# Merging the key-bias parts into one two-row matmul, and fixing the schedule knobs of the block kernel

A Trainium2 kernel in raw Bass, reviewed for correctness before it was run.

## The reference

~~~python
import numpy as np
import jax
import jax.numpy as jnp
def _softmax(x, axis=-1):
    return jax.nn.softmax(x, axis=axis)
def _gelu(x):
    return jax.nn.gelu(x, approximate=True)
def _silu(x):
    return jax.nn.silu(x)
def _sigmoid(x):
    return jax.nn.sigmoid(x)
def _layernorm(x, axis=-1, eps=1e-05):
    m = jnp.mean(x, axis=axis, keepdims=True)
    v = jnp.var(x, axis=axis, keepdims=True)
    return (x - m) / jnp.sqrt(v + eps)
def _scatter_add(tgt, idx, src, axis=0):
    return tgt.at[idx].add(src)
def _segment_sum(src, seg, n):
    return jax.ops.segment_sum(src, seg, n)
kernel_name = 'mk_seq_postln_d1_jaxref_r4_91b065'
def setup_inputs(seed: int=0):
    np.random.seed(seed)
    _w = jnp.asarray
    def _L0_attn_setup():
        import jax, jax.numpy as jnp
        import numpy as np
        EMBED_DIM = 256
        NUM_HEADS = 16
        HEAD_DIM = EMBED_DIM // NUM_HEADS
        def _feature_map(x):
            return jax.nn.elu(x) + 1.0
        def _split_heads(x, bsz, seq_len):
            return x.reshape(bsz, seq_len, NUM_HEADS, HEAD_DIM).transpose(0, 2, 1, 3)
        key = jax.random.key(seed)
        ks = jax.random.split(key, 9)
        s = 0.02
        E = EMBED_DIM
        return {'hidden_states': jax.random.normal(ks[0], (4, 1024, E), dtype=jnp.float32), 'Wq': jax.random.normal(ks[1], (E, E), dtype=jnp.float32) * s, 'bq': jnp.zeros((E,), dtype=jnp.float32), 'Wk': jax.random.normal(ks[2], (E, E), dtype=jnp.float32) * s, 'bk': jnp.zeros((E,), dtype=jnp.float32), 'Wv': jax.random.normal(ks[3], (E, E), dtype=jnp.float32) * s, 'bv': jnp.zeros((E,), dtype=jnp.float32), 'Wo': jax.random.normal(ks[4], (E, E), dtype=jnp.float32) * s, 'bo': jnp.zeros((E,), dtype=jnp.float32)}
    _L0_attn_in = _L0_attn_setup()
    def _L0_ffn_setup():
        import jax, jax.numpy as jnp
        import numpy as np
        LN_EPS = 1e-05
        def layer_norm(x, g, b):
            mu = jnp.mean(x, axis=-1, keepdims=True)
            var = jnp.mean(jnp.square(x - mu), axis=-1, keepdims=True)
            return (x - mu) * jax.lax.rsqrt(var + LN_EPS) * g + b
        def ternary_quant(w):
            scale = 1.0 / jnp.clip(jnp.mean(jnp.abs(w)), 1e-05)
            wq = jnp.clip(jnp.round(w * scale), -1.0, 1.0) / scale
            return w + jax.lax.stop_gradient(wq - w)
        key = jax.random.key(seed)
        ks = jax.random.split(key, 3)
        dim, hidden = (256, 1024)
        B, S = (8, 256)
        x = jax.random.normal(ks[0], (B, S, dim), dtype=jnp.float32)
        w1 = jax.random.normal(ks[1], (hidden, dim), dtype=jnp.float32) * 0.02
        w2 = jax.random.normal(ks[2], (dim, hidden), dtype=jnp.float32) * 0.02
        return {'x': x, 'ln1_g': jnp.ones((dim,), jnp.float32), 'ln1_b': jnp.zeros((dim,), jnp.float32), 'w1': w1, 'b1': jnp.zeros((hidden,), jnp.float32), 'ln2_g': jnp.ones((hidden,), jnp.float32), 'ln2_b': jnp.zeros((hidden,), jnp.float32), 'w2': w2, 'b2': jnp.zeros((dim,), jnp.float32)}
    _L0_ffn_in = _L0_ffn_setup()
    _d = {'L0_attn_hidden_states': _L0_attn_in['hidden_states'], 'L0_attn_Wq': _L0_attn_in['Wq'], 'L0_attn_bq': _L0_attn_in['bq'], 'L0_attn_Wk': _L0_attn_in['Wk'], 'L0_attn_bk': _L0_attn_in['bk'], 'L0_attn_Wv': _L0_attn_in['Wv'], 'L0_attn_bv': _L0_attn_in['bv'], 'L0_attn_Wo': _L0_attn_in['Wo'], 'L0_attn_bo': _L0_attn_in['bo'], 'L0_ffn_ln1_g': _L0_ffn_in['ln1_g'], 'L0_ffn_ln1_b': _L0_ffn_in['ln1_b'], 'L0_ffn_w1': _L0_ffn_in['w1'], 'L0_ffn_b1': _L0_ffn_in['b1'], 'L0_ffn_ln2_g': _L0_ffn_in['ln2_g'], 'L0_ffn_ln2_b': _L0_ffn_in['ln2_b'], 'L0_ffn_w2': _L0_ffn_in['w2'], 'L0_ffn_b2': _L0_ffn_in['b2']}
    _x0 = _d['L0_attn_hidden_states']
    _d['L0_attn_hidden_states'] = jax.random.normal(jax.random.fold_in(jax.random.key(seed), 1), (8, 1024, 256), dtype=_x0.dtype)
    del _x0
    return _d
def reference(L0_attn_hidden_states, L0_attn_Wq, L0_attn_bq, L0_attn_Wk, L0_attn_bk, L0_attn_Wv, L0_attn_bv, L0_attn_Wo, L0_attn_bo, L0_ffn_ln1_g, L0_ffn_ln1_b, L0_ffn_w1, L0_ffn_b1, L0_ffn_ln2_g, L0_ffn_ln2_b, L0_ffn_w2, L0_ffn_b2):
    def _L0_attn_ref(hidden_states, Wq, bq, Wk, bk, Wv, bv, Wo, bo):
        import jax, jax.numpy as jnp
        import numpy as np
        EMBED_DIM = 256
        NUM_HEADS = 16
        HEAD_DIM = EMBED_DIM // NUM_HEADS
        def _feature_map(x):
            return jax.nn.elu(x) + 1.0
        def _split_heads(x, bsz, seq_len):
            return x.reshape(bsz, seq_len, NUM_HEADS, HEAD_DIM).transpose(0, 2, 1, 3)
        bsz, tgt_len, _ = hidden_states.shape
        q = _feature_map(hidden_states @ Wq.T + bq)
        k = _feature_map(hidden_states @ Wk.T + bk)
        v = hidden_states @ Wv.T + bv
        q = _split_heads(q, bsz, tgt_len)
        k = _split_heads(k, bsz, tgt_len)
        v = _split_heads(v, bsz, tgt_len)
        KV = jnp.einsum('bhsd,bhsm->bhmd', k, v)
        Z = 1.0 / (jnp.einsum('bhsd,bhd->bhs', q, k.sum(axis=2)) + 1e-06)
        attn = jnp.einsum('bhsd,bhmd,bhs->bshm', q, KV, Z)
        attn = attn.reshape(bsz, tgt_len, EMBED_DIM)
        return attn @ Wo.T + bo
    def _L0_ffn_ref(x, ln1_g, ln1_b, w1, b1, ln2_g, ln2_b, w2, b2):
        import jax, jax.numpy as jnp
        import numpy as np
        LN_EPS = 1e-05
        def layer_norm(x, g, b):
            mu = jnp.mean(x, axis=-1, keepdims=True)
            var = jnp.mean(jnp.square(x - mu), axis=-1, keepdims=True)
            return (x - mu) * jax.lax.rsqrt(var + LN_EPS) * g + b
        def ternary_quant(w):
            scale = 1.0 / jnp.clip(jnp.mean(jnp.abs(w)), 1e-05)
            wq = jnp.clip(jnp.round(w * scale), -1.0, 1.0) / scale
            return w + jax.lax.stop_gradient(wq - w)
        h = layer_norm(x, ln1_g, ln1_b)
        h = jnp.einsum('bsd,hd->bsh', h, ternary_quant(w1)) + b1
        h = jax.nn.gelu(h, approximate=False)
        h = layer_norm(h, ln2_g, ln2_b)
        out = jnp.einsum('bsh,dh->bsd', h, ternary_quant(w2)) + b2
        return out
    x = L0_attn_hidden_states
    x = _layernorm(x + _L0_attn_ref(x, L0_attn_Wq, L0_attn_bq, L0_attn_Wk, L0_attn_bk, L0_attn_Wv, L0_attn_bv, L0_attn_Wo, L0_attn_bo), axis=-1)
    x = _layernorm(x + _L0_ffn_ref(x, L0_ffn_ln1_g, L0_ffn_ln1_b, L0_ffn_w1, L0_ffn_b1, L0_ffn_ln2_g, L0_ffn_ln2_b, L0_ffn_w2, L0_ffn_b2), axis=-1)
    return x
_drawn_inputs = setup_inputs
def setup_inputs(seed=0):
    import zlib
    import numpy as np
    out = dict(_drawn_inputs(seed))
    spreads = {'L0_attn_bq': (0.0, 2.0),
     'L0_attn_bk': (0.0, 2.0),
     'L0_attn_bv': (0.0, 0.267),
     'L0_attn_bo': (0.0, 0.1),
     'L0_ffn_ln1_g': (1.0, 0.2),
     'L0_ffn_ln1_b': (0.0, 0.1),
     'L0_ffn_b1': (0.0, 0.1),
     'L0_ffn_ln2_g': (1.0, 0.2),
     'L0_ffn_ln2_b': (0.0, 0.1),
     'L0_ffn_b2': (0.0, 0.1)}
    factors = {'L0_attn_Wq': 32.133, 'L0_attn_Wk': 22.407, 'L0_attn_Wv': 8.0}
    for name, (base, spread) in spreads.items():
        noise = np.random.default_rng([zlib.crc32(name.encode()), seed]).standard_normal(out[name].shape)
        drawn = base * np.exp(spread * noise) if base else spread * noise
        out[name] = jnp.asarray(drawn.astype(out[name].dtype))
    for name, factor in factors.items():
        out[name] = (out[name] * factor).astype(out[name].dtype)
    return out
~~~

## The kernel before

This version passed the check below.

Parts that the change does not touch are left out, as marked.

~~~python
from contextlib import ExitStack
import concourse.bass as bass
from concourse import mybir
F32 = mybir.dt.float32
F32R = mybir.dt.float32r
ALU = mybir.AluOpType
ACT = mybir.ActivationFunctionType
AX = mybir.AxisListType
P = 128
ATTN_EPS = 1e-6
LN_EPS = 1e-5
SCALE_FLOOR = 1e-5
class Uses:
    def __init__(self, first, bank, banks):
        self.first, self.bank, self.banks, self.k = first, bank, banks, 0
    def take(self):
        k = self.k
        self.k += 1
        return self.first + k, (self.bank + k) % self.banks
class Half:
    def __init__(self, n, lap=0):
        self.n, self.lap, self.par = n, lap, n % 2
# ... lines 23 to 26 left out
def block_kernel(nc, x, Wq, bq, Wk, bk, Wv, bv, Wo, bo, ln1_g, ln1_b, w1, b1, ln2_g, ln2_b, w2, b2, out):
    B, S, E = x.shape
    HID = w1.shape[0]
    HEADS = 16
    HD = E // HEADS
    TOK = 512
    NH = B * S // TOK
    NT = TOK // P
    EC = E // P
    HC = HID // P
    HB = P // HD
    AW = P + HB
    VW = P + 4
    assert S == 2 * TOK and EC == 2 and HC == 8 and NT == 4 and NH % 2 == 0 and NH >= 6
    T_PRO, M_PRO, F_PRO = 17, 2 * NT, 2 * EC
    T_AT, M_AT, F_AT = [T_PRO], [M_PRO], [F_PRO]
# ... lines 43 to 47 left out
    T_PER, M_PER, F_PER = T_AT[3] - T_AT[2], M_AT[3] - M_AT[2], F_AT[3] - F_AT[2]
# ... lines 49 to 60 left out
    with ExitStack() as ctx:
        def sb(name, shape, dt=F32):
            return ctx.enter_context(nc.sbuf_tensor(name, shape, dt))
        def sem(name):
            return ctx.enter_context(nc.semaphore(name))
        T = [ctx.enter_context(nc.psum_tensor(f"T{i}", [P, 512], F32)) for i in range(3)]
        M = [ctx.enter_context(nc.psum_tensor(f"M{i}", [P, 512], F32)) for i in range(2)]
        F = [ctx.enter_context(nc.psum_tensor(f"F{i}", [P, 512], F32)) for i in range(2)]
        state = ctx.enter_context(nc.psum_tensor("state", [P, 512], F32))
        ident = sb("ident", [P, P])
        ones = sb("ones", [P, P])
        ones_r = sb("ones_r", [1, P], F32R)
        head_mask = sb("head_mask", [P, HB, HD])
        minus_half = sb("minus_half", [P, 2 * NT])
        wq_hi = sb("wq_hi", [P, EC, E], F32R)
        wq_lo = sb("wq_lo", [P, EC, E], F32R)
        wkv_hi = sb("wkv_hi", [P, EC, 2 * E], F32R)
        wkv_lo = sb("wkv_lo", [P, EC, 2 * E], F32R)
        wo_hi = sb("wo_hi", [P, EC, E], F32R)
        wo_lo = sb("wo_lo", [P, EC, E], F32R)
        w1_t = sb("w1_t", [P, EC, HID], F32R)
        w2_t = sb("w2_t", [P, HC, E], F32R)
        VEC = {"bq": (0, EC), "g1": (EC, EC), "c1": (2 * EC, EC), "b1": (3 * EC, HC),
               "g2": (3 * EC + HC, HC), "c2": (3 * EC + 2 * HC, HC)}
        NV = 3 * EC + 3 * HC
        vec = sb("vec", [P, NV])
        bq_plus_1 = sb("bq_plus_1", [P, EC])
        minus_bq = sb("minus_bq", [P, EC])
        gc2 = sb("gc2", [P, HC, 2])
        gc2_hi = sb("gc2_hi", [P, HC, 2], F32R)
        gc2_lo = sb("gc2_lo", [P, HC, 2], F32R)
        c1_parts = sb("c1_parts", [P, EC, 2], F32R)
        b1_lo = sb("b1_lo", [P, HC])
        bk_hi = sb("bk_hi", [1, E], F32R)
        bk_lo = sb("bk_lo", [1, E], F32R)
        bv_all = sb("bv_all", [P, E])
        bo_all = sb("bo_all", [P, E])
        b2_all = sb("b2_all", [P, E])
        b1_all = sb("b1_all", [P, HC])
        ce_rows = sb("ce_rows", [2, E])
        pick = sb("pick", [2, 2, P])
        c_all = sb("c_all", [P, E])
        e_all = sb("e_all", [P, E])
        abs_part = sb("abs_part", [P, 2, HC])
# ... lines 105 to 149 left out
        mean_r1 = sb("mean_r1", [P, NT])
        shift1 = sb("shift1", [P, NT])
        mean_r3 = sb("mean_r3", [P, NT])
        shift3 = sb("shift3", [P, NT])
        minus_ones = sb("minus_ones", [P, NT])
        table = sb("table", [P, 2])
        unused = sb("unused", [P, 4])
        pool_unused = sb("pool_unused", [P, 1])
        w_raw = [y1, z, attn, y2[:, 0]]
        vec_rows, bk_row = attn[0:NV, 2, 0:P], attn[0:1, 3, :]
        w1_raw, w2_raw = g[:, 0:4, :], g[:, 4:8, :]
        x_loaded = [sem("x_loaded_0"), sem("x_loaded_1")]
        w_loaded = [sem(f"w_loaded_{i}") for i in range(4)]
        ffn_loaded = [sem("w1_loaded"), sem("w2_loaded")]
        vec_loaded = sem("vec_loaded")
        rows_loaded = sem("rows_loaded")
        setup_made = sem("setup_made")
        prep = sem("prep")
        consts_made = sem("consts_made")
# ... lines 169 to 205 left out
        def load_vectors(eng, vectors):
            for name, v in vectors:
                at, n = VEC[name]
                eng.dma_start(vec_rows[at:at + n, :], v.rearrange("(c p) -> c p", p=P)).then_inc(vec_loaded, 16)
        block = ctx.enter_context(nc.Block())
        @block.sync
        def _(sp):
            def load_x(h):
                sp.dma_start(x_in[:, h.par], x_v[:, h.at(1)]).then_inc(x_loaded[h.par], 16)
            def load_w(i, w):
                sp.dma_start(w_raw[i][:, 0:EC, :], w.rearrange("(c p) e -> p c e", p=P)).then_inc(w_loaded[i], 16)
            load_w(0, Wq)
            load_x(Half(0))
            load_w(1, Wk)
            load_w(2, Wv)
            load_vectors(sp, (("b1", b1), ("g2", ln2_g), ("c2", ln2_b)))
            sp.dma_start(bk_row, bk.rearrange("(a e) -> a e", a=1)).then_inc(rows_loaded, 16)
            for dst, v in ((bv_all, bv), (bo_all, bo), (b2_all, b2)):
                sp.dma_start(dst[:], v.rearrange("(a e) -> a e", a=1).to_broadcast([P, E])).then_inc(rows_loaded, 16)
            sp.dma_start(w1_raw.rearrange("p a (b e) -> p (a b) e", e=E),
                         w1.rearrange("(j p) e -> p j e", p=P)).then_inc(ffn_loaded[0], 16)
            sp.dma_start(w2_raw.rearrange("p (c a) e -> p c (a e)", c=EC),
                         w2.rearrange("(c p) h -> p c h", p=P)).then_inc(ffn_loaded[1], 16)
            load_x(Half(1))
            load_w(3, Wo)
            for n in (0, 1):
                sp.wait_ge(t_filled, X_TURNED[n])
                sp.wait_ge(x_bo_made, n + 1)
                load_x(Half(n + 2))
            def half(h):
                if h.n + 4 < NH:
                    sp.wait_ge(t_filled, T_AT[h.n] + 2 * T_PER * h.lap)
                    sp.wait_ge(x_bo_made, h.at(1, 3))
                    load_x(h.ahead(4))
                if h.n >= 2:
                    store(h.ahead(-2))
            def store(h):
                sp.wait_ge(out_made, h.at(NT, NT))
                sp.dma_start(out_v[:, h.at(1)], y2[:, h.par]).then_inc(out_free[h.par], 16)
            half(Half(0))
            half(Half(1))
# ... lines 247 to 253 left out
            for par in (0, 1):
                sp.wait_ge(out_free[par], 16 * (NH // 2 + 1))
        @block.gpsimd
        def _(pool):
            pool.memset(ident[:], 0.0).then_inc(setup_made, 1)
            pool.memset(head_mask[:], 1.0).then_inc(setup_made, 1)
            pool.wait_ge(setup_made, 2)
# ... lines 261 to 358 left out
        def _(pe):
            def turn(tu, tiles):
                u, bank = tu.take()
                after(pe, t_drained, u - 2)
                for at, src in tiles:
                    mm = pe.transpose(T[bank][:, at * P:at * P + P], src, ident[:])
                mm.then_inc(t_filled, 1)
            def turn_x(h, tu):
                pe.wait_ge(x_loaded[h.par], 16 * (h.n // 2 + 1) + 16 * h.lap)
                for c in range(EC):
                    turn(tu, [(t, x_in[:, h.par, t, c * P:c * P + P]) for t in range(NT)])
            def project_q(h, c, fu):
                _, bank = fu.take()
                if h.n >= 3:
# ... lines 373 to 381 left out
                mm.then_inc(f_filled, 1)
            def project_kv(t, mu):
                u, bank = mu.take()
                after(pe, m_drained, u - 1)
                k = 0
                for ec in range(EC):
                    for xt, w in ((xt_hi, wkv_hi), (xt_lo, wkv_hi), (xt_hi, wkv_lo)):
                        pe.matmul(M[bank][:], xt[:, ec, t * P:t * P + P], w[:, ec], start=(k == 0), stop=False)
                        k += 1
                pe.matmul(M[bank][:, 0:E], ones_r[:], bk_hi[:], start=False, stop=False)
                pe.matmul(M[bank][:, 0:E], ones_r[:], bk_lo[:], start=False, stop=True).then_inc(m_filled, 1)
            def sum_state(h, kv_drained):
                if h.par == 0 and h.n >= 2:
                    pe.wait_ge(kv_made, (h.n // 2) * 2 * EC + 2 * EC * h.lap)
                pe.wait_ge(m_drained, kv_drained)
                for t in range(NT):
                    for c in range(EC):
                        first = h.par == 0 and t == 0
                        last = h.par == 1 and t == NT - 1
                        mm = pe.matmul(state[:, c * AW:c * AW + P + 1], k_sb[:, t, c * P:c * P + P],
# ... lines 402 to 405 left out
            def attend(h, t, tu):
# ... lines 407 to 409 left out
                u, bank = tu.take()
                pe.wait_ge(t_drained, u - 2)
                for c in range(EC):
                    mm = pe.matmul(T[bank][:, c * AW:c * AW + AW], q_t[:, h.par, c, t * P:t * P + P],
                                   kv[:, c], start=True, stop=True)
                mm.then_inc(t_filled, 1)
            def project_o(t, mu):
                u, bank = mu.take()
                pe.wait_ge(m_drained, u - 1)
                k = 0
                for ec in range(EC):
                    for a, w in ((at_hi, wo_hi), (at_lo, wo_hi), (at_hi, wo_lo)):
                        mm = pe.matmul(M[bank][:, 0:E], a[:, ec, t * P:t * P + P], w[:, ec],
                                       start=(k == 0), stop=(k == 3 * EC - 1))
                        k += 1
                mm.then_inc(m_filled, 1)
            def turn_gelu(h, part, t, tu):
                pe.wait_ge(gelu_made, h.at(HC, part * 4 + 4))
# ... lines 428 to 491 left out
            project_kv(0, mu)
            pe.wait_ge(prep, PREP_TERN1)
            turn_w1(0, tu)
            project_kv(1, mu)
# ... lines 496 to 498 left out
            turn_x(Half(2), tu)
            pe.wait_ge(prep, PREP_TERN2)
            u, bank = tu.take()
            pe.wait_ge(t_drained, u - 2)
            for j in range(HC):
                for ec in range(EC):
                    mm = pe.matmul(T[bank][:, 2 * j:2 * j + 2], w1_t[:, ec, j * P:j * P + P], c1_parts[:, ec],
                                   start=(ec == 0), stop=(ec == EC - 1))
            mm.then_inc(t_filled, 1)
            sum_state(Half(1), 2 * NT)
            assert tu.k == T_PRO and mu.k == M_PRO and fu.k == F_PRO
            def w2_times_rows(tu):
                u, bank = tu.take()
                pe.wait_ge(t_drained, u)
                for j in range(HC):
                    for part in (gc2_hi, gc2_lo):
                        mm = pe.matmul(T[bank][0:2, 0:E], part[:, j], w2_t[:, j],
                                       start=(j == 0 and part is gc2_hi), stop=(j == HC - 1 and part is gc2_lo))
                mm.then_inc(t_filled, 1)
            def spread_rows(tu):
                u, bank = tu.take()
                pe.wait_ge(t_drained, u)
                for i in range(2):
                    mm = pe.matmul(T[bank][:, i * E:i * E + E], pick[:, i], ce_rows[:], start=True, stop=True)
                mm.then_inc(t_filled, 1)
            def half(h):
                tu, mu, fu = t_uses(h), m_uses(h), f_uses(h)
                near, late = h.n < NH - 2, h.n >= 1
                if near:
                    pe.wait_ge(t_drained, tu.first - (NT if late else 0))
                    project_q(h.ahead(2), 0, fu)
                if h.n >= 2 and F2P == 0:
                    feed_2(h.ahead(-2), NT - 1, mu)
                attend(h, 0, tu)
                attend(h, 1, tu)
                if h.n >= 2 and F2P == 1:
                    feed_2(h.ahead(-2), NT - 1, mu)
                if near and KV0 == 0:
                    project_kv(0, mu)
                attend(h, 2, tu)
                attend(h, 3, tu)
                attn_drained = tu.first + tu.k
                if near and Q1 == 0:
                    project_q(h.ahead(2), 1, fu)
                if near and KV0 == 1:
                    project_kv(0, mu)
                pe.wait_ge(t_drained, attn_drained)
                for c in range(EC):
                    turn(tu, [(t, attn[:, t, c * P:c * P + P]) for t in range(NT)])
                a_turned = tu.first + tu.k
                if near:
                    project_kv(1, mu)
                    if Q1 == 1:
                        project_q(h.ahead(2), 1, fu)
                if late:
                    turn_gelu(h.ahead(-1), 1, 0, tu)
                else:
                    pe.wait_ge(prep, PREP_TERN2)
                    turn_w2(0, tu)
                pe.wait_ge(t_drained, a_turned)
                for t in range(NT):
                    project_o(t, mu)
                for t in range(1, NT):
# ... lines 562 to 568 left out
                    kv_drained = mu.first + mu.k
                pe.wait_ge(z_made, h.at(NT, NT))
                for c in range(EC):
                    turn(tu, [(t, z[:, t, c * P:c * P + P]) for t in range(NT)])
                h_turned = tu.first + tu.k
                if late:
                    feed_2(h.ahead(-1), 0, mu)
                else:
                    w2_times_rows(tu)
                if near and STATE_AFTER < 0:
                    sum_state(h.ahead(2), kv_drained)
                pe.wait_ge(t_drained, h_turned)
                for j in range(HC):
                    feed_1(h, j, fu)
                    if near and j == STATE_AFTER:
                        sum_state(h.ahead(2), kv_drained)
                    if late and j in FEED_2_AFTER:
                        feed_2(h.ahead(-1), 1 + FEED_2_AFTER.index(j), mu)
                    if h.n == 0 and j == 1:
                        spread_rows(tu)
                    if j == TURN_X_AFTER and h.n < NH - 3:
                        turn_x(h.ahead(3), tu)
                    if j >= 4:
                        turn_gelu(h, 0, j - 4, tu)
            half(Half(0))
            half(Half(1))
            with pe.Fori(0, LAPS) as lap:
                half(Half(2, lap))
                half(Half(3, lap))
            for n in TAIL:
# ... lines 599 to 606 left out
        def _(act):
            def hi_parts(sem_made, dst, tu, scale=None):
                for c in range(EC):
                    u, bank = tu.take()
                    act.wait_ge(t_filled, u + 1)
                    act.activation(dst[:, c], T[bank][:], ACT.Identity,
                                   scale=1.0 if scale is None else vcol(scale, c)).then_inc(sem_made, 1)
            def exps_q(h, c, fu):
                u, bank = fu.take()
                act.wait_ge(f_filled, u + 1)
# ... lines 617 to 621 left out
            def keys_values(h, t, mu):
                u, bank = mu.take()
                act.wait_ge(m_filled, u + 1)
                act.activation(v_sb[:, t, :, 0:P], M[bank][:, E:2 * E].rearrange("p (c m) -> p c m", c=EC),
                               ACT.Identity)
# ... lines 627 to 635 left out
            def weight_hi(dst):
                u, bank = tu.take()
                act.wait_ge(t_filled, u + 1)
                act.activation(dst, T[bank][:].rearrange("p (c e) -> p c e", c=EC),
                               ACT.Identity).then_inc(w_hi_made, 1)
# ... lines 641 to 662 left out
            hi_parts(x_hi_made, xt_hi, tu)
            act.wait_ge(prep, PREP_END)
            def half(h):
                tu, mu, fu = t_uses(h), m_uses(h), f_uses(h)
                near, late = h.n < NH - 2, h.n >= 1
                for t in range(NT):
                    tu.take()
                if h.n >= 2:
                    mu.take()
                if near:
                    exps_q(h.ahead(2), 0, fu)
                    if Q1 == 0 and KV0 == 1:
                        exps_q(h.ahead(2), 1, fu)
                    keys_values(h.ahead(2), 0, mu)
                    if Q1 == 0 and KV0 == 0:
                        exps_q(h.ahead(2), 1, fu)
                hi_parts(a_hi_made, at_hi, tu)
                for t in range(NT):
                    tu.take()
                if near:
                    keys_values(h.ahead(2), 1, mu)
                    if Q1 == 1:
                        exps_q(h.ahead(2), 1, fu)
                for t in range(NT):
                    mu.take()
                if near:
                    keys_values(h.ahead(2), 2, mu)
                    keys_values(h.ahead(2), 3, mu)
                hi_parts(h_hi_made, ht_hi, tu, scale="g1")
                if h.n == 0:
                    for _ in range(2):
                        tu.take()
                act.activation(table[:, 0:1], ones[:, 0:1], ACT.Gelu)
                for j in range(HC):
                    u, bank = fu.take()
                    act.wait_ge(f_filled, u + 1)
                    if late and j % 4 == 0:
                        act.wait_ge(g_lo_made, h.ahead(-1).at(HC, j + 4))
                    act.activation(g[:, j], F[bank][:], ACT.Gelu, scale=step[:, 0:1],
                                   bias=b1_all[:, j:j + 1]).then_inc(gelu_made, 1)
                    if j >= 1:
                        make_g_hi(h, j - 1)
                    if j == HI_X_AFTER and h.n < NH - 3:
                        hi_parts(x_hi_made, xt_hi, tu)
                make_g_hi(h, HC - 1)
                if h.n < NH - 3:
                    act.activation(table[:, 1:2], ones[:, 0:1], ACT.Exp)
            half(Half(0))
            half(Half(1))
            with act.Fori(0, LAPS) as lap:
                half(Half(2, lap))
                half(Half(3, lap))
# ... lines 715 to 717 left out
        def _(dve):
            def lo_parts(sem_made, made, hi, lo, tu, scale=None):
                for c in range(EC):
                    u, bank = tu.take()
# ... lines 722 to 724 left out
                    else:
                        ins = dve.scalar_tensor_tensor(lo[:, c], T[bank][:], vcol(scale, c), f32(hi[:, c]),
                                                       ALU.mult, ALU.subtract)
                    ins.then_inc(t_drained, 1)
            def make_q(h, c, fu):
                _, bank = fu.take()
                dve.wait_ge(exp_q_made, h.at(EC, c + 1))
                dve.scalar_tensor_tensor(q_t[:, h.par, c], F[bank][:], bq_plus_1[:, c:c + 1], exp_q[:, c],
                                         ALU.add, ALU.max).then_inc(q_made, 1)
            def make_k(h, t, mu):
                _, bank = mu.take()
                dve.wait_ge(exp_k_made, h.at(NT, t + 1))
                dve.tensor_tensor(k_sb[:, t], exp_k[:, t % 2], M[bank][:, 0:E], ALU.max).then_inc(m_drained, 1)
            def carry_wait():
                dve.memset(unused[:, 3:4], 0.0)
            def make_kv(h):
                done = (h.n // 2) + h.lap
                dve.wait_ge(state_summed, done + 1)
                sums = state[:, 0:EC * AW].rearrange("p (c w) -> p c w", c=EC)
                dve.tensor_copy(k_sum[:], sums[:, :, P:P + 1]).then_inc(state_step, 1)
                dve.wait_ge(state_step, 3 * done + 1)
                for c in range(EC):
                    dve.scalar_tensor_tensor(kv_raw[:, c], bv_all[:, c * P:c * P + P], k_sum[:, c],
                                             state[:, c * AW:c * AW + P], ALU.mult, ALU.add).then_inc(state_step, 1)
                dve.wait_ge(state_step, 3 * done + 3)
                for c in range(EC):
                    dve.tensor_tensor(kv[:, c, 0:P], kv_raw[:, c], head_mask[:].rearrange("p h m -> p (h m)"),
                                      ALU.mult).then_inc(kv_made, 1)
                    dve.tensor_scalar(kv[:, c, P:AW], head_mask[:, :, 0], k_sum[:, c], None,
                                      ALU.mult).then_inc(kv_made, 1)
            def attn_sums(bank):
                return T[bank][:, 0:EC * AW].rearrange("p (c w) -> p c w", c=EC)
            def make_attn(h, tu, pair):
                if True:
                    tiles = [(t, *tu.take()) for t in (pair, pair + 1)]
                    for t, u, bank in tiles:
                        dve.wait_ge(t_filled, u + 1)
                        dve.tensor_scalar(den[:, t].rearrange("p (c h) -> p c h", c=EC), attn_sums(bank)[:, :, P:AW],
                                          ATTN_EPS, None, ALU.add).then_inc(attn_step, 1)
                    for i, (t, u, bank) in enumerate(tiles):
                        dve.wait_ge(attn_step, h.at(2 * NT, 2 * pair + 1 + i))
                        dve.reciprocal(inv_den[:, t], den[:, t]).then_inc(attn_step, 1)
                    for i, (t, u, bank) in enumerate(tiles):
                        dve.wait_ge(attn_step, h.at(2 * NT, 2 * pair + 3 + i))
                        dve.tensor_tensor(attn[:, t].rearrange("p (c h m) -> p c h m", c=EC, h=HB),
                                          attn_sums(bank)[:, :, 0:P].rearrange("p c (h m) -> p c h m", h=HB),
                                          inv_den[:, t].rearrange("p (c h) -> p c h", c=EC)[:, :, :, None]
                                          .to_broadcast([P, EC, HB, HD]), ALU.mult).then_inc(t_drained, 1)
            def gelu_stats(part, t, tu):
                u, bank = tu.take()
                dve.wait_ge(t_filled, u + 1)
                dve.bn_stats(st2[:, t, part], T[bank][:]).then_inc(t_drained, 1)
            def gelu_moments(h, stats_drained):
                dve.wait_ge(t_drained, stats_drained)
                after(dve, r2_made, h.at(3, 0))
                carry_wait()
                for t in range(NT):
                    dve.bn_aggr(mv2[:, t], st2[:, t].rearrange("p a s -> p (a s)")).then_inc(ln2_step, 1)
                dve.wait_ge(ln2_step, h.at(NT + 2, NT))
                dve.tensor_scalar(var2[:], mv2[:, :, 1], LN_EPS, None, ALU.add).then_inc(ln2_step, 1)
                dve.tensor_scalar(minus_mean2[:], mv2[:, :, 0], -1.0, None, ALU.mult).then_inc(ln2_step, 1)
            def make_y1(h, mu):
                dve.wait_ge(x_bo_made, h.at(1, 1))
                after(dve, x1_made, h.at(NT, 0))
                for t in range(NT + 1):
                    if t < NT:
                        u, bank = mu.take()
                        dve.wait_ge(m_filled, u + 1)
                        dve.tensor_tensor(y1[:, t], M[bank][:, 0:E], x_bo[:, h.par, t], ALU.add).then_inc(m_drained, 1)
                    if t >= 1:
                        dve.wait_ge(m_drained, u if t < NT else u + 1)
# ... lines 796 to 800 left out
                dve.wait_ge(ln1_step, h.at(2 * NT + 2, 2 * NT))
                dve.tensor_scalar(var1[:, 0], mv1[:, :, 1], LN_EPS, None, ALU.add).then_inc(ln1_step, 1)
                dve.tensor_scalar(var1[:, 1], mv1[:, :, 1], 1.0 + LN_EPS, LN_EPS * LN_EPS, ALU.mult,
                                  ALU.add).then_inc(ln1_step, 1)
            def make_z(h):
                if h.n < NH - 2:
# ... lines 807 to 819 left out
            def y2_moments(h, drained):
# ... lines 821 to 828 left out
                dve.wait_ge(ln3_step, h.at(2 * NT + 1, 2 * NT))
                dve.tensor_scalar(var3[:], mv3[:, :, 1], LN_EPS, None, ALU.add).then_inc(ln3_step, 1)
            def make_g_lo(h, j):
                dve.wait_ge(g_hi_made, h.at(HC, j + 1))
                dve.scalar_tensor_tensor(g_lo[:, h.par, j], g[:, j], vcol("g2", j), f32(g_hi[:, h.par, j]), ALU.mult,
                                         ALU.subtract).then_inc(g_lo_made, 1)
            steps = [0]
            def done(ins):
                steps[0] += 1
                ins.then_inc(prep, 1)
# ... lines 839 to 841 left out
            def weight_lo(n, hi, lo):
                u, bank = tu.take()
                dve.wait_ge(w_hi_made, n)
                dve.tensor_tensor(lo, T[bank][:].rearrange("p (c e) -> p c e", c=EC), f32(hi),
                                  ALU.subtract).then_inc(t_drained, 1)
            dve.wait_ge(setup_made, 10)
            weight_lo(1, wq_hi[:], wq_lo[:])
# ... lines 849 to 851 left out
            u, bank = tu.take()
            dve.wait_ge(t_filled, u + 1)
            dve.tensor_copy(vec[:], T[bank][:, 0:NV]).then_inc(t_drained, 1)
            dve.wait_ge(t_drained, u + 1)
            done(dve.tensor_scalar(bq_plus_1[:], vec[:, 0:EC], 1.0, None, ALU.add))
            done(dve.tensor_scalar(minus_bq[:], vec[:, 0:EC], -1.0, None, ALU.mult))
            done(dve.tensor_copy(gc2[:, :, 0], vec[:, VEC["g2"][0]:VEC["g2"][0] + HC]))
            done(dve.tensor_copy(gc2[:, :, 1], vec[:, VEC["c2"][0]:VEC["c2"][0] + HC]))
            dve.wait_ge(rows_loaded, 64)
            done(dve.tensor_scalar(bk_row, bk_row, 1.0, None, ALU.add))
            assert steps[0] == PREP_VEC
            settled()
            done(dve.tensor_copy(bk_hi[:], bk_row))
            settled()
            done(dve.tensor_tensor(bk_lo[:], bk_row, f32(bk_hi[:]), ALU.subtract))
            assert steps[0] == PREP_BK
            def sum_abs(i, w, first, end):
                dve.wait_ge(ffn_loaded[i], 16)
                done(dve.tensor_reduce(abs_part[:, i, first:end],
                                       w.rearrange("p a (b e) -> p (a b) e", e=E)[:, first:end], AX.X, ALU.add,
                                       apply_absolute_value=True))
            def round_w(i, w):
                settled()
                done(dve.tensor_scalar(w, w, quant[:, i:i + 1], ROUND, ALU.mult, ALU.add))
# ... lines 876 to 890 left out
            u, bank = tu.take()
            dve.wait_ge(t_filled, u + 1)
            dve.tensor_scalar(mean_abs[:], T[bank][:, 0:2], 1.0 / (E * HID), SCALE_FLOOR, ALU.mult,
                              ALU.max).then_inc(t_drained, 1)
            dve.wait_ge(t_drained, u + 1)
            done(dve.reciprocal(quant[:], mean_abs[:]))
            settled()
# ... lines 898 to 931 left out
            for par in (0, 1):
                dve.memset(unused[:, par:par + 1], 0.0).then_inc(out_free[par], 16)
            make_k(Half(1), 3, mu)
            lo_parts(x_hi_made, 2 * EC, xt_hi, xt_lo, tu)
            u, bank = tu.take()
            dve.wait_ge(t_filled, u + 1)
            products = T[bank][:, 0:2 * HC].rearrange("p (j i) -> p j i", i=2)
            done(dve.scalar_tensor_tensor(b1_lo[:], products[:, :, 1], step[:, 0:1],
                                          vec[:, VEC["b1"][0]:VEC["b1"][0] + HC], ALU.mult, ALU.add))
            settled()
            dve.scalar_tensor_tensor(b1_all[:], products[:, :, 0], step[:, 0:1], b1_lo[:], ALU.mult,
                                     ALU.add).then_inc(t_drained, 1)
            dve.wait_ge(t_drained, u + 1)
            done(dve.memset(unused[:, 2:3], 0.0))
            assert steps[0] == PREP_END and tu.k == T_PRO
            make_kv(Half(1))
            def make_ce_rows(tu):
                u, bank = tu.take()
                dve.wait_ge(t_filled, u + 1)
                dve.tensor_copy(ce_rows[:], T[bank][0:2, 0:E]).then_inc(t_drained, 1)
            def make_ce(tu):
                u, bank = tu.take()
                dve.wait_ge(t_filled, u + 1)
                dve.tensor_copy(c_all[:], T[bank][:, 0:E]).then_inc(consts_made, 1)
                dve.scalar_tensor_tensor(e_all[:], T[bank][:, E:2 * E], step[:, 1:2], b2_all[:], ALU.mult,
                                         ALU.add).then_inc(consts_made, 1)
                dve.wait_ge(consts_made, 2)
                dve.memset(unused[:, 2:3], 0.0).then_inc(t_drained, 1)
            def half(h):
                tu, mu, fu = t_uses(h), m_uses(h), f_uses(h)
                near, late = h.n < NH - 2, h.n >= 1
                if h.n >= 2 and DRP == 0:
                    make_y2(h.ahead(-2), NT - 1, mu)
                make_attn(h, tu, 0)
                if h.n >= 2 and DRP == 1:
                    make_y2(h.ahead(-2), NT - 1, mu)
                make_attn(h, tu, 2)
                if h.n >= 2 and DRP == 2:
                    make_y2(h.ahead(-2), NT - 1, mu)
                if near:
                    make_q(h.ahead(2), 0, fu)
                    make_k(h.ahead(2), 0, mu)
                lo_parts(a_hi_made, h.at(EC), at_hi, at_lo, tu)
                if near:
                    make_k(h.ahead(2), 1, mu)
                if late:
                    gelu_stats(1, 0, tu)
                else:
# ... lines 980 to 992 left out
                        clip_w2(t, tu)
                    if near:
                        make_k(h.ahead(2), t, mu)
                stats_drained = tu.first + tu.k
                lo_parts(h_hi_made, h.at(EC), ht_hi, ht_lo, tu, scale="g1")
                if h.n == 0:
                    make_ce_rows(tu)
                if late:
                    gelu_moments(h.ahead(-1), stats_drained)
                    if Y20 < 0:
                        make_y2(h.ahead(-1), 0, mu)
                if h.n >= 2 and Y2M < 0:
                    y2_moments(h.ahead(-2), mu.first + mu.k)
                if near and h.par == 1 and MAKE_KV_AFTER < 0:
                    make_kv(h.ahead(2))
                for j in range(HC):
                    if late and j == Y20:
                        make_y2(h.ahead(-1), 0, mu)
                    if h.n >= 2 and j == Y2M:
                        y2_moments(h.ahead(-2), mu.first + mu.k)
                    if j >= 4:
                        gelu_stats(0, j - 4, tu)
                    make_g_lo(h, j)
                    if near and h.par == 1 and j == MAKE_KV_AFTER:
                        make_kv(h.ahead(2))
                    if h.n == 0 and j == 1:
                        make_ce(tu)
                    if late and j in FEED_2_AFTER:
                        t = 1 + FEED_2_AFTER.index(j)
                        make_y2(h.ahead(-1), t, mu)
                    if j == LO_X_AFTER and h.n < NH - 3:
                        lo_parts(x_hi_made, h.ahead(3).at(EC), xt_hi, xt_lo, tu)
            half(Half(0))
            half(Half(1))
            with dve.Fori(0, LAPS) as lap:
                half(Half(2, lap))
                half(Half(3, lap))
            for n in TAIL:
                half(Half(n))
            last = Half(NH - 1)
            tu, mu = t_uses(Half(NH)), m_uses(Half(NH))
            make_y2(Half(NH - 2), NT - 1, mu)
            y2_moments(Half(NH - 2), mu.first + mu.k)
            for t in range(NT):
                gelu_stats(1, t, tu)
            gelu_moments(last, tu.first + tu.k)
            for t in range(NT):
                make_y2(last, t, mu)
            y2_moments(last, mu.first + mu.k)
PREP_VEC = 5
PREP_BK = 7
PREP_ABS = 11
PREP_TERN1 = 15
PREP_TERN2 = 21
PREP_END = 25
X_TURNED = (3, 9)
ROUND = 1.5 * 2 ** 23
F2P = 1
KV0 = 1
Q1 = 1
STATE_AFTER = -1
TURN_X_AFTER = 2
HI_X_AFTER = 3
DRP = 2
MAKE_KV_AFTER = -1
LO_X_AFTER = 2
Y2M = -1
FEED_2_AFTER = (1, 3)
Y20 = -1
LAPS = 5
TAIL = (12, 13, 14, 15)
_INS = ['L0_attn_hidden_states', 'L0_attn_Wq', 'L0_attn_bq', 'L0_attn_Wk', 'L0_attn_bk', 'L0_attn_Wv', 'L0_attn_bv',
        'L0_attn_Wo', 'L0_attn_bo', 'L0_ffn_ln1_g', 'L0_ffn_ln1_b', 'L0_ffn_w1', 'L0_ffn_b1', 'L0_ffn_ln2_g',
        'L0_ffn_ln2_b', 'L0_ffn_w2', 'L0_ffn_b2']
def kernel(**inputs):
    import numpy as _np
    import concourse.bacc as _bacc
    from concourse import mybir as _mybir
# ... lines 1071 to 1073 left out
    for name in _INS:
        a = _np.ascontiguousarray(inputs[name])
        arrays[f"in_{name}"] = a
        args.append(nc.dram_tensor(f"in_{name}", a.shape, _mybir.dt.from_np(a.dtype), kind="ExternalInput").ap())
    shape = inputs['L0_attn_hidden_states'].shape
    args.append(nc.dram_tensor("out_0", shape, _mybir.dt.float32, kind="ExternalOutput").ap())
# ... lines 1080 to 1083 left out
~~~

## The change

The key bias is kept as a rounded part and a remainder, and each was added to the K projection by its own one-row matmul. Both parts now sit on two partitions of one tile, so a single K=2 matmul against a two-row tile of ones adds them. The vector engine builds that tile from two broadcast copies of the bias, using columns of the identity as row selectors. The tuning constants are replaced by fixed placements. On the vector engine the last `make_y2` of a half moves between the two attention pairs, and the first moves into the gelu loop.

~~~diff
--- before.py
+++ after.py
@@ -68,9 +68,9 @@
         F = [ctx.enter_context(nc.psum_tensor(f"F{i}", [P, 512], F32)) for i in range(2)]
         state = ctx.enter_context(nc.psum_tensor("state", [P, 512], F32))
         ident = sb("ident", [P, P])
         ones = sb("ones", [P, P])
-        ones_r = sb("ones_r", [1, P], F32R)
+        ones_r = sb("ones_r", [2, P], F32R)
         head_mask = sb("head_mask", [P, HB, HD])
         minus_half = sb("minus_half", [P, 2 * NT])
         wq_hi = sb("wq_hi", [P, EC, E], F32R)
         wq_lo = sb("wq_lo", [P, EC, E], F32R)
@@ -90,10 +90,11 @@
         gc2_hi = sb("gc2_hi", [P, HC, 2], F32R)
         gc2_lo = sb("gc2_lo", [P, HC, 2], F32R)
         c1_parts = sb("c1_parts", [P, EC, 2], F32R)
         b1_lo = sb("b1_lo", [P, HC])
-        bk_hi = sb("bk_hi", [1, E], F32R)
-        bk_lo = sb("bk_lo", [1, E], F32R)
+        bk_parts = sb("bk_parts", [2, E], F32R)
+        bk_last = sb("bk_last", [2, E])
+        row_sign = sb("row_sign", [2, 1])
         bv_all = sb("bv_all", [P, E])
         bo_all = sb("bo_all", [P, E])
         b2_all = sb("b2_all", [P, E])
         b1_all = sb("b1_all", [P, HC])
@@ -155,9 +156,9 @@
         table = sb("table", [P, 2])
         unused = sb("unused", [P, 4])
         pool_unused = sb("pool_unused", [P, 1])
         w_raw = [y1, z, attn, y2[:, 0]]
-        vec_rows, bk_row = attn[0:NV, 2, 0:P], attn[0:1, 3, :]
+        vec_rows, bk_row = attn[0:NV, 2, 0:P], attn[0:2, 3, :]
         w1_raw, w2_raw = g[:, 0:4, :], g[:, 4:8, :]
         x_loaded = [sem("x_loaded_0"), sem("x_loaded_1")]
         w_loaded = [sem(f"w_loaded_{i}") for i in range(4)]
         ffn_loaded = [sem("w1_loaded"), sem("w2_loaded")]
@@ -218,9 +219,9 @@
             load_x(Half(0))
             load_w(1, Wk)
             load_w(2, Wv)
             load_vectors(sp, (("b1", b1), ("g2", ln2_g), ("c2", ln2_b)))
-            sp.dma_start(bk_row, bk.rearrange("(a e) -> a e", a=1)).then_inc(rows_loaded, 16)
+            sp.dma_start(bk_row, bk.rearrange("(a e) -> a e", a=1).to_broadcast([2, E])).then_inc(rows_loaded, 16)
             for dst, v in ((bv_all, bv), (bo_all, bo), (b2_all, b2)):
                 sp.dma_start(dst[:], v.rearrange("(a e) -> a e", a=1).to_broadcast([P, E])).then_inc(rows_loaded, 16)
             sp.dma_start(w1_raw.rearrange("p a (b e) -> p (a b) e", e=E),
                          w1.rearrange("(j p) e -> p j e", p=P)).then_inc(ffn_loaded[0], 16)
@@ -387,10 +388,9 @@
                 for ec in range(EC):
                     for xt, w in ((xt_hi, wkv_hi), (xt_lo, wkv_hi), (xt_hi, wkv_lo)):
                         pe.matmul(M[bank][:], xt[:, ec, t * P:t * P + P], w[:, ec], start=(k == 0), stop=False)
                         k += 1
-                pe.matmul(M[bank][:, 0:E], ones_r[:], bk_hi[:], start=False, stop=False)
-                pe.matmul(M[bank][:, 0:E], ones_r[:], bk_lo[:], start=False, stop=True).then_inc(m_filled, 1)
+                pe.matmul(M[bank][:, 0:E], ones_r[:], bk_parts[:], start=False, stop=True).then_inc(m_filled, 1)
             def sum_state(h, kv_drained):
                 if h.par == 0 and h.n >= 2:
                     pe.wait_ge(kv_made, (h.n // 2) * 2 * EC + 2 * EC * h.lap)
                 pe.wait_ge(m_drained, kv_drained)
@@ -526,31 +526,24 @@
                 near, late = h.n < NH - 2, h.n >= 1
                 if near:
                     pe.wait_ge(t_drained, tu.first - (NT if late else 0))
                     project_q(h.ahead(2), 0, fu)
-                if h.n >= 2 and F2P == 0:
-                    feed_2(h.ahead(-2), NT - 1, mu)
                 attend(h, 0, tu)
                 attend(h, 1, tu)
-                if h.n >= 2 and F2P == 1:
+                if h.n >= 2:
                     feed_2(h.ahead(-2), NT - 1, mu)
-                if near and KV0 == 0:
-                    project_kv(0, mu)
                 attend(h, 2, tu)
                 attend(h, 3, tu)
                 attn_drained = tu.first + tu.k
-                if near and Q1 == 0:
-                    project_q(h.ahead(2), 1, fu)
-                if near and KV0 == 1:
+                if near:
                     project_kv(0, mu)
                 pe.wait_ge(t_drained, attn_drained)
                 for c in range(EC):
                     turn(tu, [(t, attn[:, t, c * P:c * P + P]) for t in range(NT)])
                 a_turned = tu.first + tu.k
                 if near:
                     project_kv(1, mu)
-                    if Q1 == 1:
-                        project_q(h.ahead(2), 1, fu)
+                    project_q(h.ahead(2), 1, fu)
                 if late:
                     turn_gelu(h.ahead(-1), 1, 0, tu)
                 else:
                     pe.wait_ge(prep, PREP_TERN2)
@@ -574,20 +567,18 @@
                 if late:
                     feed_2(h.ahead(-1), 0, mu)
                 else:
                     w2_times_rows(tu)
-                if near and STATE_AFTER < 0:
+                if near:
                     sum_state(h.ahead(2), kv_drained)
                 pe.wait_ge(t_drained, h_turned)
                 for j in range(HC):
                     feed_1(h, j, fu)
-                    if near and j == STATE_AFTER:
-                        sum_state(h.ahead(2), kv_drained)
                     if late and j in FEED_2_AFTER:
                         feed_2(h.ahead(-1), 1 + FEED_2_AFTER.index(j), mu)
                     if h.n == 0 and j == 1:
                         spread_rows(tu)
-                    if j == TURN_X_AFTER and h.n < NH - 3:
+                    if j == 2 and h.n < NH - 3:
                         turn_x(h.ahead(3), tu)
                     if j >= 4:
                         turn_gelu(h, 0, j - 4, tu)
             half(Half(0))
@@ -670,20 +661,15 @@
                 if h.n >= 2:
                     mu.take()
                 if near:
                     exps_q(h.ahead(2), 0, fu)
-                    if Q1 == 0 and KV0 == 1:
-                        exps_q(h.ahead(2), 1, fu)
                     keys_values(h.ahead(2), 0, mu)
-                    if Q1 == 0 and KV0 == 0:
-                        exps_q(h.ahead(2), 1, fu)
                 hi_parts(a_hi_made, at_hi, tu)
                 for t in range(NT):
                     tu.take()
                 if near:
                     keys_values(h.ahead(2), 1, mu)
-                    if Q1 == 1:
-                        exps_q(h.ahead(2), 1, fu)
+                    exps_q(h.ahead(2), 1, fu)
                 for t in range(NT):
                     mu.take()
                 if near:
                     keys_values(h.ahead(2), 2, mu)
@@ -701,9 +687,9 @@
                     act.activation(g[:, j], F[bank][:], ACT.Gelu, scale=step[:, 0:1],
                                    bias=b1_all[:, j:j + 1]).then_inc(gelu_made, 1)
                     if j >= 1:
                         make_g_hi(h, j - 1)
-                    if j == HI_X_AFTER and h.n < NH - 3:
+                    if j == 3 and h.n < NH - 3:
                         hi_parts(x_hi_made, xt_hi, tu)
                 make_g_hi(h, HC - 1)
                 if h.n < NH - 3:
                     act.activation(table[:, 1:2], ones[:, 0:1], ACT.Exp)
@@ -754,23 +740,22 @@
                                       ALU.mult).then_inc(kv_made, 1)
             def attn_sums(bank):
                 return T[bank][:, 0:EC * AW].rearrange("p (c w) -> p c w", c=EC)
             def make_attn(h, tu, pair):
-                if True:
-                    tiles = [(t, *tu.take()) for t in (pair, pair + 1)]
-                    for t, u, bank in tiles:
-                        dve.wait_ge(t_filled, u + 1)
-                        dve.tensor_scalar(den[:, t].rearrange("p (c h) -> p c h", c=EC), attn_sums(bank)[:, :, P:AW],
-                                          ATTN_EPS, None, ALU.add).then_inc(attn_step, 1)
-                    for i, (t, u, bank) in enumerate(tiles):
-                        dve.wait_ge(attn_step, h.at(2 * NT, 2 * pair + 1 + i))
-                        dve.reciprocal(inv_den[:, t], den[:, t]).then_inc(attn_step, 1)
-                    for i, (t, u, bank) in enumerate(tiles):
-                        dve.wait_ge(attn_step, h.at(2 * NT, 2 * pair + 3 + i))
-                        dve.tensor_tensor(attn[:, t].rearrange("p (c h m) -> p c h m", c=EC, h=HB),
-                                          attn_sums(bank)[:, :, 0:P].rearrange("p c (h m) -> p c h m", h=HB),
-                                          inv_den[:, t].rearrange("p (c h) -> p c h", c=EC)[:, :, :, None]
-                                          .to_broadcast([P, EC, HB, HD]), ALU.mult).then_inc(t_drained, 1)
+                tiles = [(t, *tu.take()) for t in (pair, pair + 1)]
+                for t, u, bank in tiles:
+                    dve.wait_ge(t_filled, u + 1)
+                    dve.tensor_scalar(den[:, t].rearrange("p (c h) -> p c h", c=EC), attn_sums(bank)[:, :, P:AW],
+                                      ATTN_EPS, None, ALU.add).then_inc(attn_step, 1)
+                for i, (t, u, bank) in enumerate(tiles):
+                    dve.wait_ge(attn_step, h.at(2 * NT, 2 * pair + 1 + i))
+                    dve.reciprocal(inv_den[:, t], den[:, t]).then_inc(attn_step, 1)
+                for i, (t, u, bank) in enumerate(tiles):
+                    dve.wait_ge(attn_step, h.at(2 * NT, 2 * pair + 3 + i))
+                    dve.tensor_tensor(attn[:, t].rearrange("p (c h m) -> p c h m", c=EC, h=HB),
+                                      attn_sums(bank)[:, :, 0:P].rearrange("p c (h m) -> p c h m", h=HB),
+                                      inv_den[:, t].rearrange("p (c h) -> p c h", c=EC)[:, :, :, None]
+                                      .to_broadcast([P, EC, HB, HD]), ALU.mult).then_inc(t_drained, 1)
             def gelu_stats(part, t, tu):
                 u, bank = tu.take()
                 dve.wait_ge(t_filled, u + 1)
                 dve.bn_stats(st2[:, t, part], T[bank][:]).then_inc(t_drained, 1)
@@ -860,11 +845,13 @@
             dve.wait_ge(rows_loaded, 64)
             done(dve.tensor_scalar(bk_row, bk_row, 1.0, None, ALU.add))
             assert steps[0] == PREP_VEC
             settled()
-            done(dve.tensor_copy(bk_hi[:], bk_row))
+            done(dve.tensor_copy(bk_parts[:], bk_row))
+            done(dve.tensor_scalar(bk_last[:], bk_row, ident[0:2, 1:2], None, ALU.mult))
+            done(dve.tensor_tensor(row_sign[:], ident[0:2, 0:1], ident[0:2, 1:2], ALU.subtract))
             settled()
-            done(dve.tensor_tensor(bk_lo[:], bk_row, f32(bk_hi[:]), ALU.subtract))
+            done(dve.scalar_tensor_tensor(bk_parts[:], f32(bk_parts[:]), row_sign[:], bk_last[:], ALU.mult, ALU.add))
             assert steps[0] == PREP_BK
             def sum_abs(i, w, first, end):
                 dve.wait_ge(ffn_loaded[i], 16)
                 done(dve.tensor_reduce(abs_part[:, i, first:end],
@@ -959,16 +946,12 @@
                 dve.memset(unused[:, 2:3], 0.0).then_inc(t_drained, 1)
             def half(h):
                 tu, mu, fu = t_uses(h), m_uses(h), f_uses(h)
                 near, late = h.n < NH - 2, h.n >= 1
-                if h.n >= 2 and DRP == 0:
-                    make_y2(h.ahead(-2), NT - 1, mu)
                 make_attn(h, tu, 0)
-                if h.n >= 2 and DRP == 1:
+                if h.n >= 2:
                     make_y2(h.ahead(-2), NT - 1, mu)
                 make_attn(h, tu, 2)
-                if h.n >= 2 and DRP == 2:
-                    make_y2(h.ahead(-2), NT - 1, mu)
                 if near:
                     make_q(h.ahead(2), 0, fu)
                     make_k(h.ahead(2), 0, mu)
                 lo_parts(a_hi_made, h.at(EC), at_hi, at_lo, tu)
@@ -998,30 +981,24 @@
                 if h.n == 0:
                     make_ce_rows(tu)
                 if late:
                     gelu_moments(h.ahead(-1), stats_drained)
-                    if Y20 < 0:
-                        make_y2(h.ahead(-1), 0, mu)
-                if h.n >= 2 and Y2M < 0:
+                if h.n >= 2:
                     y2_moments(h.ahead(-2), mu.first + mu.k)
-                if near and h.par == 1 and MAKE_KV_AFTER < 0:
+                if near and h.par == 1:
                     make_kv(h.ahead(2))
                 for j in range(HC):
-                    if late and j == Y20:
+                    if late and j == 0:
                         make_y2(h.ahead(-1), 0, mu)
-                    if h.n >= 2 and j == Y2M:
-                        y2_moments(h.ahead(-2), mu.first + mu.k)
                     if j >= 4:
                         gelu_stats(0, j - 4, tu)
                     make_g_lo(h, j)
-                    if near and h.par == 1 and j == MAKE_KV_AFTER:
-                        make_kv(h.ahead(2))
                     if h.n == 0 and j == 1:
                         make_ce(tu)
                     if late and j in FEED_2_AFTER:
                         t = 1 + FEED_2_AFTER.index(j)
                         make_y2(h.ahead(-1), t, mu)
-                    if j == LO_X_AFTER and h.n < NH - 3:
+                    if j == 2 and h.n < NH - 3:
                         lo_parts(x_hi_made, h.ahead(3).at(EC), xt_hi, xt_lo, tu)
             half(Half(0))
             half(Half(1))
             with dve.Fori(0, LAPS) as lap:
@@ -1039,27 +1016,16 @@
             for t in range(NT):
                 make_y2(last, t, mu)
             y2_moments(last, mu.first + mu.k)
 PREP_VEC = 5
-PREP_BK = 7
-PREP_ABS = 11
-PREP_TERN1 = 15
-PREP_TERN2 = 21
-PREP_END = 25
+PREP_BK = 9
+PREP_ABS = 13
+PREP_TERN1 = 17
+PREP_TERN2 = 23
+PREP_END = 27
 X_TURNED = (3, 9)
 ROUND = 1.5 * 2 ** 23
-F2P = 1
-KV0 = 1
-Q1 = 1
-STATE_AFTER = -1
-TURN_X_AFTER = 2
-HI_X_AFTER = 3
-DRP = 2
-MAKE_KV_AFTER = -1
-LO_X_AFTER = 2
-Y2M = -1
 FEED_2_AFTER = (1, 3)
-Y20 = -1
 LAPS = 5
 TAIL = (12, 13, 14, 15)
 _INS = ['L0_attn_hidden_states', 'L0_attn_Wq', 'L0_attn_bq', 'L0_attn_Wk', 'L0_attn_bk', 'L0_attn_Wv', 'L0_attn_bv',
         'L0_attn_Wo', 'L0_attn_bo', 'L0_ffn_ln1_g', 'L0_ffn_ln1_b', 'L0_ffn_w1', 'L0_ffn_b1', 'L0_ffn_ln2_g',
~~~

## The check

The check is the build for the chip, then a run in the instruction-level simulator with its race detector on. The run must end, and the outputs must be finite and agree with the reference within bounds. The ways it can end:

A. it passes
B. a data race: two accesses to the same memory (SBUF, PSUM or DRAM) that nothing orders, a PSUM bank conflict among them
C. a semaphore race: a wait that different increments can meet, or an increment or clear that is not ordered with a wait and can change what the wait sees
D. deadlock or hang: instructions wait on each other for ever, whether the build finds the cycle, the simulator stops, or the run times out
E. NaN or inf turns up in an output or on the way
F. wrong values: finite, but they differ from the reference by more than the check allows
G. a read of memory that was never written or still holds another tile's data, or an access out of bounds
H. the build refuses the kernel: no space, an operand or instruction that the hardware rules do not allow, or a check of the builder such as low-precision accumulation
I. the chip stops the program with an error

## The review, before the run

**Bias tile.**
- `bk_row` becomes `attn[0:2, 3, :]`, filled by a broadcast DMA. It overlaps neither `vec_rows` (row 2) nor raw Wv (rows 0 and 1).
- There are still four row DMAs, so `dve.wait_ge(rows_loaded, 64)` is exact.
- `tensor_copy` puts hi = round(bk+1) on both rows.
- `ident[0:2, 1:2]` is (0, 1), so `bk_last` is (0, bk+1). `row_sign` is (1,0)−(0,1) = (1,−1).
- After `settled()`, row 0 is hi·1+0 = hi and row 1 is −hi+(bk+1) = lo. These are the two old operands.
- The in-place operation is element for element. All operands start at partition 0.
- `ident` is covered by the earlier `dve.wait_ge(setup_made, 10)`, provided the Pool finishes it within the first ten steps.

**Step counts.** Five steps reach `PREP_VEC`. Three more plus the combining one give 9 = `PREP_BK`. The later constants all rise by 2 and the asserts on `steps[0]` guard them. PE waits that use the names move along.

**Matmul.** `ones_r` [2,128] against `bk_parts` [2,256] writes `M[bank][:, 0:E]` with `start=False, stop=True`. Columns, bank and the single `m_filled` increment are unchanged. K=2 sums hi and lo in fp32.

**`ones_r` writer.** It is not shown. A write through `ones_r[:]` from a constant covers both rows. A copy from `ones[0:1, :]` would mismatch in shape, and a write to row 0 alone would leave row 1 unwritten. This place deserves the least trust.

**M order.** From half 2 on, while `near`, PE uses are: feed_2(h−2,3), kv0, kv1, four project_o, kv2, kv3, feed_2(h−1,0..2). The DVE takes y2(h−2,3), k0, k1, four y1, k2, k3, y2(h−1,0..2). Both moves keep that order, so use numbers and banks agree.

**`make_y2(h-2, NT-1)` between the attention pairs.** PE issues attend 0, attend 1, feed_2, attend 2, attend 3. With three T banks, attend 3 needs only attention tile 0 drained, which `make_attn(h, tu, 0)` does before `make_y2`. The feed_2 that the DVE awaits precedes attend 2. No cycle. `attn_step` counts are untouched.

**`make_y2(h-1, 0)` at j == 0.**
- `make_kv` now comes first. It awaits `state_summed`, and PE runs `sum_state` after feed_2(h−1,0), needing only keys already drained.
- PE's feed_2(h−1,1) after j=1 needs k3 drained. Feed_2(h−1,2) after j=3 needs y2(h−1,0), which the DVE does at j=0.
- The DVE needs no later gelu to get there. No cycle.

**`y2_moments`.**
- Its `mu.first + mu.k` is one smaller: `mu.first`+9 while `near`, +5 in the last two halves. It still covers y2(h−2,3), the first use.
- It reads the other parity of `y2` from the one `make_y2(h-1, 0)` writes.
- It could have leaned on the r2 wait for Pool's reads of the third-norm scratch. But the epilogue already runs `y2_moments(Half(NH - 2), ...)` before `gelu_moments(last, ...)`, without a fresh r2 wait, and that passed.
- Pool had to finish r2(h−1) before r3(h−2) under the old DVE order. The new order asks less.

**kv and state.** `make_kv` follows the DVE's waits on all four attend tiles, so `kv` is no longer being read. The next `sum_state` that starts a group waits on `kv_made`.

**Knob removal.** PE keeps its old placements: feed_2 after attend 1, kv0 after attend 3, q1 after kv1, `turn_x` at 2. ACT agrees: `exps_q` 1 after keys 1, hi parts at 3. The T order is unchanged. A removed name left in an unshown line would stop the build.

**Space.** `bk_parts` and `bk_last` take the bytes of the two old tiles. `row_sign` adds four bytes per partition before padding. The SBUF page counts about 208 KiB usable; this kernel reuses buffers heavily, so a small risk remains.

Chances: A 0.86, B 0.025, C 0.01, D 0.015, E 0.005, F 0.02, G 0.015, H 0.045, I 0.005.

Forecast: A.

## The result

The version passed the check.

## Why

The version passed the check, so the build, the simulator's race detector and the comparison all accept it. What follows is why the riskiest places hold, read from the code. No version with only part of the change was run.

**Building `bk_parts`.** The broadcast DMA puts `bk` on both rows of `attn[0:2, 3, :]`, and one is added to both.
- `tensor_copy` writes the rounded value, hi, on both rows.
- `ident[0:2, 1:2]` is (0, 1), so `bk_last` is (0, bk+1). `row_sign` is (1, −1).
- The last step gives hi·1+0 on row 0 and −hi+(bk+1) on row 1. These are the old `bk_hi` and `bk_lo`.
- The second `settled()` stands between the three producers and the instruction that reads them. Without it, `row_sign` would be a per-partition scalar read right after it was written. The Trainium skill's page "VectorE: DVE Perf Modes" reports such a read, of a `tensor_reduce` result with no semaphore between, as stale on trn2.

**The row of ones.** The line that fills `ones_r` is left out. A row 1 that was never written would hold NaN in the simulator, and the matmul's read of it would end the run as a read of memory that was never written (G). The pass therefore shows that the row was written. It does not prove the value there exactly. Row 1 carries only a rounding remainder, so a wrong finite factor might stay inside the bounds, which are not given.

**Step counts.** Two more `done(...)` calls move `PREP_BK` from 7 to 9 and each later constant by 2. The asserts in view fix `PREP_VEC`, `PREP_BK` and `PREP_END`. A literal 7 left in some wait would have let a reader start before the combining step.

**`make_y2(h.ahead(-2), NT - 1, mu)` between the attention pairs.** PE issues attend 0, attend 1, `feed_2`, attend 2, attend 3. In `attend`, `pe.wait_ge(t_drained, u - 2)` makes attend 3 need attention tile 0 drained, and `make_attn(h, tu, 0)` drains it before `make_y2`. Suppose instead that `feed_2` came after attend 3 and `make_y2` before the first pair. Then DVE would wait for `feed_2`, and PE would wait at attend 3 for DVE.

**`make_y2(h.ahead(-1), 0, mu)` at `j == 0`.** It still takes the M use right after k3, or after the last y1 in the final two halves. Use numbers and banks agree with PE.
- `make_kv` now comes before it and waits for `sum_state`. PE reaches `sum_state` after `feed_2(h.ahead(-1), 0, mu)`, which in a `near` half needs key tile 2 drained. `sum_state` itself waits for all four key tiles. DVE has drained them all by then.
- PE's feed after `j == 3` needs this `make_y2`, and DVE does it at `j == 0`.
- At `j == 2` it would have come after the tile 1 add of `j == 1`. The two adds would then have swapped banks.

**`y2_moments`.** Its bound is now `mu.first + 9` in `near` halves and `mu.first + 5` in the last two. Both cover the first M use, the latest of the adds it depends on. The earlier kernel's epilogue already called it before `gelu_moments(last, ...)`, with no new wait on r2 in the printed lines, and passed.

**Open.** The bodies of `make_y2`, `feed_2` and `settled`, the first lines of `y2_moments` and most of the Pool program are left out. The M waits of `feed_2` are taken to follow those printed in `project_kv` and `project_o`. That they order the moved accesses rests on the clean run.

## On a chip

No run on a chip is shown, so speed, real bank timing and the chip's float32r rounding of the bias parts stay open. By the Trainium skill's page "VectorE: DVE Perf Modes", a hang can follow a VectorE instruction whose two SBUF inputs start in different quadrants. In the code, the inputs of the new bias steps all start at partition 0, so that case does not arise from them.

## The review in hindsight

The forecast was right. The deciding steps were the worked values of the two bias rows and the tracing of both moved `make_y2` calls against PE's order. They included the find that "attend 3 needs only attention tile 0 drained". Naming the unseen writer of `ones_r` as the least trusted place was sound, and the pass closes the unwritten case.

There are two small flaws. "The later constants all rise by 2 and the asserts on `steps[0]` guard them" claims more than the printed lines show. Only the asserts for `PREP_VEC`, `PREP_BK` and `PREP_END` can be seen. The M order was written out for `near` halves from half 2 on alone; half 1, where `make_y2(h.ahead(-1), 0, mu)` moves too, was left out. For the last two halves only the count of 5 was given, though the order holds there too: one y2, four y1, three y2 on both engines.

## What to carry to other kernels

When a consumer moves within one engine's program, list the bank uses of both engines in order. Check that the numbering still matches and that no wait now depends on something behind it. When one-row operands are merged into a matmul with more rows, check that every row of both operands is written, and compute each row's value from its selectors. After adding counted steps, check each constant that waits on the count, and keep a semaphore wait between the write of a per-partition scalar and its reader on VectorE.
